# Recurrent scan re-cut from 16 to 28 segments per sequence, with token and state buffers handled per step instead of per pair of steps

A Trainium2 kernel in raw Bass, reviewed for correctness before it was run.

## The reference

~~~python
import numpy as np
import jax
import jax.numpy as jnp
def _softmax(x, axis=-1):
    return jax.nn.softmax(x, axis=axis)
def _gelu(x):
    return jax.nn.gelu(x, approximate=True)
def _silu(x):
    return jax.nn.silu(x)
def _sigmoid(x):
    return jax.nn.sigmoid(x)
def _layernorm(x, axis=-1, eps=1e-5):
    m = jnp.mean(x, axis=axis, keepdims=True)
    v = jnp.var(x, axis=axis, keepdims=True)
    return (x - m) / jnp.sqrt(v + eps)
def _scatter_add(tgt, idx, src, axis=0):
    return tgt.at[idx].add(src)
def _segment_sum(src, seg, n):
    return jax.ops.segment_sum(src, seg, n)
kernel_name = 'mk_conv_attn_hybrid_d2_conv_nhwc128_65abf6'
def setup_inputs(seed: int = 0):
    np.random.seed(seed)
    _w = jnp.asarray
    def _rec_inputs():
        import jax
        import jax.numpy as jnp
        _gk = jax.random.key(seed)
        x = -0.0002023 + 1 * jax.random.normal(jax.random.fold_in(_gk, 1), (16, 56, 56, 128), jnp.float32)
        return x
    x = _rec_inputs()
    def _L0_conv_setup():
        import jax, jax.numpy as jnp
        import numpy as np
        WS = 7
        DISP = WS // 2
        HEADS = 4
        HEAD_DIM = 32
        DIM = 128
        INNER = HEADS * HEAD_DIM
        B, H, W = (16, 56, 56)
        NW_H, NW_W = (H // WS, W // WS)
        def _create_mask(ws, disp, upper_lower, left_right):
            mask = np.zeros((ws * ws, ws * ws), dtype=np.float32)
            if upper_lower:
                mask[-disp * ws:, :-disp * ws] = -np.inf
                mask[:-disp * ws, -disp * ws:] = -np.inf
            if left_right:
                mask = mask.reshape(ws, ws, ws, ws)
                mask[:, -disp:, :, :-disp] = -np.inf
                mask[:, :-disp, :, -disp:] = -np.inf
                mask = mask.reshape(ws * ws, ws * ws)
            return mask
        _UL = _create_mask(WS, DISP, True, False)
        _LR = _create_mask(WS, DISP, False, True)
        _MASK_NP = np.zeros((NW_H * NW_W, WS * WS, WS * WS), dtype=np.float32)
        _MASK_NP[-NW_W:] += _UL
        _MASK_NP[NW_W - 1::NW_W] += _LR
        MASK = jnp.asarray(_MASK_NP)
        _idx = np.array([[x, y] for x in range(WS) for y in range(WS)])
        REL_IDX = jnp.asarray(_idx[None, :, :] - _idx[:, None, :] + WS - 1)
        key = jax.random.key(seed)
        k1, k2, k3, k4, k5 = jax.random.split(key, 5)
        return {'x': jax.random.normal(k1, (B, H, W, DIM), dtype=jnp.float32), 'w_qkv': jax.random.normal(k2, (DIM, 3 * INNER), dtype=jnp.float32) * DIM ** (-0.5), 'pos_emb': jax.random.normal(k3, (2 * WS - 1, 2 * WS - 1), dtype=jnp.float32), 'w_out': jax.random.normal(k4, (INNER, DIM), dtype=jnp.float32) * INNER ** (-0.5), 'b_out': jax.random.normal(k5, (DIM,), dtype=jnp.float32) * 0.01}
    _L0_conv_all = _L0_conv_setup()
    _L0_conv_in = {k: v for k, v in _L0_conv_all.items() if k in ('w_qkv', 'pos_emb', 'w_out', 'b_out', )}
    del _L0_conv_all
    def _L1_attn_setup():
        import jax, jax.numpy as jnp
        import numpy as np
        B, T, D = (4, 2048, 128)
        key = jax.random.key(seed)
        k1, k2, k3 = jax.random.split(key, 3)
        x = jax.random.normal(k1, (B, T, D), dtype=jnp.float32)
        lim = 1.0 / np.sqrt(D)
        W = jax.random.uniform(k2, (3 * D, D), dtype=jnp.float32, minval=-lim, maxval=lim)
        b = jax.random.uniform(k3, (3 * D,), dtype=jnp.float32, minval=-lim, maxval=lim)
        return {'x': x, 'W': W, 'b': b}
    _L1_attn_all = _L1_attn_setup()
    _L1_attn_in = {k: v for k, v in _L1_attn_all.items() if k in ('W', 'b', )}
    del _L1_attn_all
    def _L1_ffn_setup():
        import jax, jax.numpy as jnp
        import numpy as np
        BN_EPS = 1e-05
        key = jax.random.key(seed)
        k1, k2, k3 = jax.random.split(key, 3)
        B, T, I, H = (64, 2048, 128, 128)
        x = jax.random.normal(k1, (B, T, I), dtype=jnp.float32)
        W = jax.random.normal(k2, (H, I), dtype=jnp.float32) * (1.0 / np.sqrt(I))
        V = jnp.linalg.qr(jax.random.normal(k3, (H, H), dtype=jnp.float32))[0]
        gamma = jnp.ones((H,), dtype=jnp.float32)
        beta = jnp.zeros((H,), dtype=jnp.float32)
        return {'x': x, 'W': W, 'V': V, 'gamma': gamma, 'beta': beta}
    _L1_ffn_all = _L1_ffn_setup()
    _L1_ffn_in = {k: v for k, v in _L1_ffn_all.items() if k in ('W', 'V', 'gamma', 'beta', )}
    del _L1_ffn_all
    return {
        "x": x,
        "L0_conv_w_qkv": _L0_conv_in["w_qkv"],
        "L0_conv_pos_emb": _L0_conv_in["pos_emb"],
        "L0_conv_w_out": _L0_conv_in["w_out"],
        "L0_conv_b_out": _L0_conv_in["b_out"],
        "L1_attn_W": _L1_attn_in["W"],
        "L1_attn_b": _L1_attn_in["b"],
        "L1_ffn_W": _L1_ffn_in["W"],
        "L1_ffn_V": _L1_ffn_in["V"],
        "L1_ffn_gamma": _L1_ffn_in["gamma"],
        "L1_ffn_beta": _L1_ffn_in["beta"],
    }
def reference(x, L0_conv_w_qkv, L0_conv_pos_emb, L0_conv_w_out, L0_conv_b_out, L1_attn_W, L1_attn_b, L1_ffn_W, L1_ffn_V, L1_ffn_gamma, L1_ffn_beta):
    import jax
    import jax.numpy as jnp
    def _L0_conv_ref(x, w_qkv, pos_emb, w_out, b_out):
        import jax, jax.numpy as jnp
        import numpy as np
        WS = 7
        DISP = WS // 2
        HEADS = 4
        HEAD_DIM = 32
        DIM = 128
        INNER = HEADS * HEAD_DIM
        B, H, W = (16, 56, 56)
        NW_H, NW_W = (H // WS, W // WS)
        def _create_mask(ws, disp, upper_lower, left_right):
            mask = np.zeros((ws * ws, ws * ws), dtype=np.float32)
            if upper_lower:
                mask[-disp * ws:, :-disp * ws] = -np.inf
                mask[:-disp * ws, -disp * ws:] = -np.inf
            if left_right:
                mask = mask.reshape(ws, ws, ws, ws)
                mask[:, -disp:, :, :-disp] = -np.inf
                mask[:, :-disp, :, -disp:] = -np.inf
                mask = mask.reshape(ws * ws, ws * ws)
            return mask
        _UL = _create_mask(WS, DISP, True, False)
        _LR = _create_mask(WS, DISP, False, True)
        _MASK_NP = np.zeros((NW_H * NW_W, WS * WS, WS * WS), dtype=np.float32)
        _MASK_NP[-NW_W:] += _UL
        _MASK_NP[NW_W - 1::NW_W] += _LR
        MASK = jnp.asarray(_MASK_NP)
        _idx = np.array([[x, y] for x in range(WS) for y in range(WS)])
        REL_IDX = jnp.asarray(_idx[None, :, :] - _idx[:, None, :] + WS - 1)
        scale = HEAD_DIM ** (-0.5)
        x = jnp.roll(x, (-DISP, -DISP), axis=(1, 2))
        b = x.shape[0]
        qkv = x @ w_qkv
        q, k, v = jnp.split(qkv, 3, axis=-1)
        def to_windows(t):
            t = t.reshape(b, NW_H, WS, NW_W, WS, HEADS, HEAD_DIM)
            return t.transpose(0, 5, 1, 3, 2, 4, 6).reshape(b, HEADS, NW_H * NW_W, WS * WS, HEAD_DIM)
        q, k, v = (to_windows(q), to_windows(k), to_windows(v))
        dots = jnp.einsum('bhwid,bhwjd->bhwij', q, k) * scale
        bias = pos_emb[REL_IDX[:, :, 0], REL_IDX[:, :, 1]]
        dots = dots + bias[None, None, None] + MASK[None, None]
        attn = jax.nn.softmax(dots, axis=-1)
        out = jnp.einsum('bhwij,bhwjd->bhwid', attn, v)
        out = out.reshape(b, HEADS, NW_H, NW_W, WS, WS, HEAD_DIM)
        out = out.transpose(0, 2, 4, 3, 5, 1, 6).reshape(b, H, W, INNER)
        out = out @ w_out + b_out
        return jnp.roll(out, (DISP, DISP), axis=(1, 2))
    def _L1_attn_ref(x, W, b):
        import jax, jax.numpy as jnp
        import numpy as np
        B, T, D = (4, 2048, 128)
        Bx, Tx, Dx = x.shape
        qkv = (x @ W.T + b).reshape(Bx, Tx, 3, Dx)
        q, k, v = (qkv[:, :, 0], qkv[:, :, 1], qkv[:, :, 2])
        q = jax.nn.elu(q) + 1.0
        k = jax.nn.elu(k) + 1.0
        kv = jnp.einsum('bti,btj->btij', k, v)
        kv_cum = jnp.cumsum(kv, axis=1)
        k_cum = jnp.cumsum(k, axis=1)
        num = jnp.einsum('bti,btij->btj', q, kv_cum)
        den = jnp.einsum('bti,bti->bt', q, k_cum)[..., None] + 1e-06
        return num / den
    def _L1_ffn_ref(x, W, V, gamma, beta):
        import jax, jax.numpy as jnp
        import numpy as np
        BN_EPS = 1e-05
        B, T, H = (x.shape[0], x.shape[1], W.shape[0])
        Wx = jnp.einsum('bti,hi->bth', x, W)
        flat = Wx.reshape(B * T, H)
        mean = jnp.mean(flat, axis=0)
        var = jnp.var(flat, axis=0)
        Wx = ((flat - mean) * jax.lax.rsqrt(var + BN_EPS) * gamma + beta).reshape(B, T, H)
        Vt = V.T
        def step(yt, wx_t):
            yt = jax.nn.sigmoid(wx_t + yt @ Vt)
            return (yt, yt)
        y0 = jnp.zeros((B, H), dtype=Wx.dtype)
        _, ys = jax.lax.scan(step, y0, jnp.swapaxes(Wx, 0, 1))
        return jnp.swapaxes(ys, 0, 1)
    def _gn(v, G=32, eps=1e-5):
        B_, H_, W_, C_ = v.shape
        g = v.reshape(B_, H_, W_, G, C_ // G)
        m = jnp.mean(g, axis=(1, 2, 4), keepdims=True)
        s = jnp.var(g, axis=(1, 2, 4), keepdims=True)
        return ((g - m) / jnp.sqrt(s + eps)).reshape(v.shape)
    def _ln_c(v, eps=1e-6):
        m = jnp.mean(v, axis=-1, keepdims=True)
        s = jnp.var(v, axis=-1, keepdims=True)
        return (v - m) / jnp.sqrt(s + eps)
    def _ln_t(v, eps=1e-5):
        m = jnp.mean(v, axis=-1, keepdims=True)
        s = jnp.var(v, axis=-1, keepdims=True)
        return (v - m) / jnp.sqrt(s + eps)
    def _to_tokens(v):
        B_, H_, W_, C_ = v.shape
        return v.reshape(B_, H_ * W_, C_)
    def _from_tokens(t, like):
        return t.reshape(like.shape)
    x = x + _L0_conv_ref(_gn(x), L0_conv_w_qkv, L0_conv_pos_emb, L0_conv_w_out, L0_conv_b_out)
    t = _to_tokens(x)
    t = t + _L1_attn_ref(_ln_t(t), L1_attn_W, L1_attn_b)
    t = t + _L1_ffn_ref(_ln_t(t), L1_ffn_W, L1_ffn_V, L1_ffn_gamma, L1_ffn_beta)
    x = _from_tokens(t, x)
    return x
_drawn_inputs = setup_inputs
def setup_inputs(seed=0):
    import zlib
    import numpy as np
    out = dict(_drawn_inputs(seed))
    spreads = {'L1_ffn_gamma': (1.0, 0.594), 'L1_ffn_beta': (0.0, 0.469)}
    factors = {'L0_conv_b_out': 5.829}
    for name, (base, spread) in spreads.items():
        noise = np.random.default_rng([zlib.crc32(name.encode()), seed]).standard_normal(out[name].shape)
        drawn = base * np.exp(spread * noise) if base else spread * noise
        out[name] = jnp.asarray(drawn.astype(out[name].dtype))
    for name, factor in factors.items():
        out[name] = (out[name] * factor).astype(out[name].dtype)
    return out
~~~

## The kernel before

This version passed the check below.

Parts that the change does not touch are left out, as marked.

~~~python
from contextlib import ExitStack
import concourse.bass as bass
from concourse import mybir
F32 = mybir.dt.float32
ALU = mybir.AluOpType
ACT = mybir.ActivationFunctionType
AX = mybir.AxisListType
B, H, W, C = 16, 56, 56, 128
T = H * W
WS, DISP = 7, 3
HEADS, HD = 4, 32
WIN = WS * WS
NWR = H // WS
NWC = W // WS
ROWTOK = WS * W
NU = B * NWR
WPAD = 64
GROUP = 4
GN_EPS, LN_EPS, BN_EPS, DEN_EPS = 1e-5, 1e-5, 1e-5, 1e-6
CH = 112
NTILE = 4
SEGP = 128
SEGS = 16
STEPS = T // SEGS
COLS = B * SEGS
HALF = COLS // 2
SQ = 32
QUADS = C // SQ
NB = COLS // SQ
SF = SQ + 1
WARM = 12
AGREE = 5e-7
def at_least(eng, sem, value):
    if not isinstance(value, int) or value > 0:
        eng.wait_ge(sem, value)
def pipeline(step, first, last, unroll, following, join, prepare):
    for n in range(first, last):
        def other():
            if n in prepare or n >= join:
                next(following)
        step(n, n % unroll, other)
# ... lines 42 to 45 left out
def inside(n, count):
    return not isinstance(n, int) or 0 <= n < count
def build(nc, x_cm, x_tok, w_qkv, bias_d, w_out, b_out, attn_wt, attn_b, ffn_w, ffn_wt, ffn_vt, gamma, beta,
          ident_d, shift_mask_d, masks_d, group_d, own_d, out, agree=AGREE):
    x1 = nc.dram_tensor("x1", (B, T, C), F32, kind="Internal").ap()
    t2 = nc.dram_tensor("t2", (C, STEPS, NB, SF), F32, kind="Internal").ap()
    top = ExitStack()
    def sb(name, shape, stack=top):
        return stack.enter_context(nc.sbuf_tensor("k_" + name, shape, F32))
    psum = top.enter_context(nc.psum_tensor("k_psum", [128, 8 * 512], F32))
# ... lines 56 to 60 left out
    flag = top.enter_context(nc.sbuf_tensor("k_flag", [1, 1], mybir.dt.int32))
    signals = {label: top.enter_context(nc.semaphore(f"sc_{label}")) for label in SCAN_SIGNALS}
    ffn = Recurrence(nc, top, t2, ident, ones, exponent, gram, bank)
    with ExitStack() as ctx:
# ... lines 65 to 73 left out
        with nc.If(again > 0):
            with nc.Fori(0, SEGS - 1):
                hand_over(nc, ffn.start, ffn.final)
                clear(nc, signals)
                with nc.Block() as block:
                    scan(nc, block, t2, out, MAIN_PLAN, ffn, signals, ident, bank)
    top.close()
def window_attention(nc, x_cm, x_tok, x1, w_qkv, w_out, b_out, shift_mask_d, position_d, ident_d, group_d, own_d,
                     ident, ones, exponent, psum, bank, ctx, block, linear, ffn):
    local = ExitStack()
    if True:
        def sb(name, shape):
            return local.enter_context(nc.sbuf_tensor("wa_" + name, shape, F32))
        def sem(name):
            return ctx.enter_context(nc.semaphore(name))
        S = 4
        XS = 16
        AHEAD = 15
        STATS = 11
        PAIRS = NWC // 2
        EDGE = WS - DISP
        LANES = WPAD + WIN
# ... lines 96 to 99 left out
        position = sb("position", [128, WIN])
        shift_mask = sb("shift_mask", [128, 2 * PAIRS, WIN])
        bias = sb("bias", [128, 2, PAIRS, 2, WIN])
        xT = sb("xT", [128, XS, ROWTOK])
        stats = sb("stats", [128, 2, NWR, 6])
# ... lines 105 to 115 left out
        spare = sb("spare", [1, 1])
        prob = sb("prob", [128, S, 2, PAIRS, 2, WPAD])
        peak = sb("peak", [128, S, PAIRS * HEADS])
        total = sb("total", [128, S, PAIRS * HEADS])
# ... lines 120 to 160 left out
        STORES = {wr: len(place(wr)) for wr in range(NWR)}
# ... lines 162 to 168 left out
        JOIN = NU - 3
        FILL = 4
        if True:
            @block.sync
            def _(sp):
# ... lines 174 to 178 left out
                def load_tokens(n, k):
# ... lines 180 to 182 left out
                    tiles = tiles_in(k)
                    sp.dma_start(xw[:, k % S, 0:tiles.stop - tiles.start, :], x_tok[n // 2, :, tiles, :]).then_inc(t_loaded[k % S], 16)
                def store(n, k):
                    if not inside(n, NU):
                        return
                    sp.wait_ge(summed, n + 1)
                    wr, k = k % NWR, k % S
                    for t, tiles, token, p, q in place(wr):
                        dst = x1[n // NWR, token:token + tiles * (q - p), :].rearrange("(a p) c -> p a c", p=q - p)
                        sp.dma_start(dst, y[p:q, k, t:t + tiles, :]).then_inc(stored[k], 16)
                for n in range(0, NWR, 2):
                    load_channels(n, n)
# ... lines 195 to 209 left out
            def _(pe):
# ... lines 211 to 214 left out
                def group_moments(n, k):
# ... lines 216 to 222 left out
                    if inside(n, NU):
                        pe.wait_ge(q_out, n + 1)
                    nc.tensor.matmul(b_group, group[:, :], spread[:, ((k + 2) // NWR) % 2, :], start=True, stop=True).then_inc(group_ready, 1)
                    if m == 0:
                        keep_warm(10)
                def queries(n, k):
                    if inside(n, NU):
                        at_least(pe, q_out, n)
                        if k % NWR == NWR - 1 and inside(n + 1, NU):
                            pe.wait_ge(group_out, (n + 1) // NWR + 1)
                        nc.tensor.matmul(b_q[:, 0:ROWTOK], wqkv[:, 0:C], xn[:, k % S, :, 0:WIN], start=True, stop=True).then_inc(q_ready, 1)
                def keys(n, k):
                    if inside(n, NU):
# ... lines 236 to 239 left out
                        at_least(pe, k_out, n)
                        nc.tensor.matmul(b_k[:, 0:ROWTOK], wqkv[:, C:2 * C], xn[:, k % S, :, 0:WIN], start=True, stop=True).then_inc(k_ready, 1)
                def values(n, k):
                    if not inside(n, NU):
# ... lines 244 to 326 left out
            def _(dve):
# ... lines 328 to 345 left out
                def aggregate(n, k):
# ... lines 347 to 355 left out
                    nc.vector.scalar_tensor_tensor(spread[:, i, 2:3], spread[:, i, 1:2], spread[:, i, 1:2], spread[:, i, 2:3],
                                                   ALU.mult, ALU.add).then_inc(spread_out, 1)
                def group_variance(n, k):
                    if k % NWR != NWR - 2 or not inside(n + 2, NU):
# ... lines 360 to 365 left out
                    nc.vector.scalar_tensor_tensor(variance[:, i, 0:1], grouped[:, i, 0:1], grouped[:, i, 1:2], grouped[:, i, 2:3],
                                                   ALU.mult, ALU.add).then_inc(var_out, 1)
                    dve.wait_ge(var_out, m + 1)
                    nc.vector.tensor_scalar(variance[:, i, 1:2], variance[:, i, 0:1], 0.0, GN_EPS, ALU.max, ALU.add).then_inc(var_kept, 1)
                def add_up(n, k):
                    if inside(n, NU):
                        dve.wait_ge(raised, n + 1)
                        nc.vector.tensor_reduce(total[:, k % S, :], softmax_view(prob, k % S), AX.X, ALU.add).then_inc(totalled, 1)
                def invert(n, k):
                    if inside(n, NU):
                        dve.wait_ge(totalled, n + 1)
                        at_least(dve, weighted, n - S + 1)
                        nc.vector.reciprocal(inv[:, k % S, :], total[:, k % S, :]).then_inc(inverted, 1)
                def residual(n, k):
                    if not inside(n, NU):
                        return
# ... lines 382 to 386 left out
                    nc.vector.tensor_tensor(y[:, k, 0:count].rearrange("p a b -> p (a b)"), b_y[0:CH, 0:count * C],
                                            xb[:, k, 0:count].rearrange("p a b -> p (a b)"), ALU.add).then_inc(summed, 1)
                def values_out(n, k):
                    if not inside(n, NU):
# ... lines 391 to 400 left out
                def add_bias(n, k):
# ... lines 402 to 405 left out
                    nc.vector.tensor_tensor(prob[:, k % S].rearrange("p a b c d -> p a (b c) d")[:, :, :, 0:WIN],
                                            b_s[:, :, 0:ROWTOK].rearrange("p a (b c) -> p a b c", c=WIN),
                                            bias[:, int(k % NWR == NWR - 1)].rearrange("p a b c -> p (a b) c").unsqueeze(1).broadcast_to([128, 2, 2 * PAIRS, WIN]),
                                            ALU.add).then_inc(biased, 1)
                def find_peak(n, k):
                    if inside(n, NU):
# ... lines 412 to 502 left out
            def _(pool):
# ... lines 504 to 518 left out
                def normalise(n, k):
# ... lines 520 to 526 left out
                    nc.gpsimd.tensor_scalar(xn[:, k % S, :, 0:WIN], xT[:, k % XS, :].rearrange("p (w t) -> p w t", w=NWC),
                                            rstd[:, i, :], shift[:, i, :], ALU.mult, ALU.add).then_inc(normed, 1)
                def lower(n, k):
                    if inside(n, NU):
# ... lines 531 to 540 left out
                def keep_tokens(n, k):
# ... lines 542 to 549 left out
                    nc.gpsimd.tensor_tensor(xb[:, k, 0:count], xw[:, k, 0:count], bout[:, :].unsqueeze(1).broadcast_to([CH, count, C]),
                                            ALU.add).then_inc(x_kept, 1)
                def step(n, k, other):
                    root(n, k)
# ... lines 554 to 565 left out
def linear_attention(nc, ctx, x1, t2, attn_wt, attn_b, masks_d, ident, ones, exponent, gram, bank,
                     ffn, signals, ffn_data):
    if True:
        def sb(name, shape):
            return ctx.enter_context(nc.sbuf_tensor("la_" + name, shape, F32))
        def sem(name):
            return ctx.enter_context(nc.semaphore(name))
        E = C + 1
        P = 128
        UNITS = B * T // (2 * P)
        CHUNKS = 2 * UNITS
        S = 4
        XS = 8
        AHEAD = 7
        ROWS = UNITS + AHEAD
# ... lines 581 to 647 left out
        EARLY = -(-EARLY_BLOCKS * SQ * STEPS // (2 * P))
        EARLY_AT = EARLY + 14
        if True:
# ... lines 651 to 688 left out
            def tensor(pe, released):
                pe.wait_ge(consts, 48)
                nc.tensor.matmul(b_gram[:, 0:3 * C], ones[:, :], raw[:, :], start=True, stop=True).then_inc(summed, 1)
                yield
                pe.wait_ge(folded, 1)
                yield
                def turn_tokens(n):
                    if not inside(n, UNITS):
                        return
# ... lines 698 to 701 left out
                    for a in range(2):
                        mm = nc.tensor.transpose(b_u[:, a * P:(a + 1) * P], u[:, n % S, a, :], ident[:, :])
                    mm.then_inc(u_turned, 1)
                def queries_and_keys(n):
                    if not inside(n, UNITS):
# ... lines 707 to 744 left out
                def outer(n, a):
# ... lines 746 to 756 left out
                    nc.tensor.matmul(b_kv[:, 0:E], kt[part, n % S, a, :], ve[part, n % S, a, :], start=fresh, stop=True,
                                     skip_group_check=True).then_inc(kv_ready, 1)
                def numerators(n):
                    if not inside(n, UNITS):
# ... lines 761 to 806 left out
            def scalar(act):
# ... lines 808 to 810 left out
                def turned_out(n):
                    if not inside(n, UNITS):
                        return
                    act.wait_ge(u_turned, n + 1)
                    at_least(act, qk_ready, n - S + 1)
                    at_least(act, v_ready, n - S + 1)
                    nc.scalar.activation(uT[:, n % S, :], b_u[:, 0:2 * P], ACT.Identity, bias=plus_one[:, 0:1]).then_inc(u_out, 1)
                def exps(n):
                    if not inside(n, UNITS):
# ... lines 820 to 836 left out
                def keep_state(n, a):
# ... lines 838 to 841 left out
                    at_least(act, num_ready, (c + 1 - S) // 2 + 1)
                    nc.scalar.activation(state[:, (c + 1) % S, :], b_kv[:, 0:E], ACT.Copy).then_inc(kept, 1)
                def scale_tokens(n):
                    if not inside(n, UNITS):
# ... lines 846 to 863 left out
            def gpsimd(pool):
# ... lines 865 to 867 left out
                def statistics(n):
# ... lines 869 to 873 left out
                    nc.gpsimd.tensor_scalar(spread[:, used], mv[:, n % S].rearrange("p l a m -> p (l a) m")[:, used, 1], LN_EPS, None,
                                            ALU.add).then_inc(spread_out, 1)
                    pool.wait_ge(spread_out, n + 1)
                    at_least(pool, normed, min(UNITS, n - S + 1))
# ... lines 878 to 880 left out
                def remember(n):
                    if inside(n, UNITS):
                        pool.wait_ge(rooted, n + AHEAD + 1)
                        nc.gpsimd.tensor_copy(tn[:, n % XS, :, :, SQ], rstd[:, (n + AHEAD) % S, 2:4].unsqueeze(2).broadcast_to([P, 2, QUADS])).then_inc(tabled, 1)
                for n in steps:
                    statistics(n + 3)
# ... lines 887 to 891 left out
            def vector(dve):
                dve.wait_ge(summed, 1)
                nc.vector.tensor_copy(fold[:, :], b_gram[:, 0:3 * C]).then_inc(summed_out, 1)
                yield
# ... lines 896 to 909 left out
                link(nc.vector.tensor_tensor(fold[:, :], bias[:, :], fold[:, :], ALU.subtract))
                nc.vector.scalar_tensor_tensor(wt[:, :], fold[:, :], 1.0 / C, raw[:, :], ALU.mult, ALU.add).then_inc(folded, 1)
                yield
                def normalise(n):
# ... lines 914 to 945 left out
                def denominators(n):
                    if inside(n, UNITS):
                        dve.wait_ge(num_ready, n + 1)
                        nc.vector.tensor_scalar(den[:, :, :], quotient_bank(n)[:, 0:2 * E].rearrange("p (a b) -> p a b", a=2)[:, :, C:E],
                                                DEN_EPS, None, ALU.add).then_inc(den_ready, 1)
                def measure(n):
                    if not inside(n, ROWS):
# ... lines 953 to 957 left out
                    for which, m in ((0, n), (1, n - AHEAD)):
                        if inside(m, UNITS):
                            for a in range(2):
                                tokens = tn[:, m % XS, a, :, 0:SQ] if which else xc[:, m % XS, a, :]
                                last = nc.vector.bn_stats(stats[:, n % S, which, a, :], tokens)
                    last.then_inc(measured, 1)
# ... lines 964 to 977 left out
                def attend(n):
                    if inside(n, UNITS):
# ... lines 980 to 983 left out
                        for a in range(2):
                            last = nc.vector.scalar_tensor_tensor(tn[:, n % XS, a, :, 0:SQ], quads(held[:, a * E:a * E + C]), rden[:, a, :],
                                                                  quads(xc[:, n % XS, a, :]), ALU.mult, ALU.add)
                        last.then_inc(attended, 1)
                for n in steps:
# ... lines 989 to 1003 left out
                at_least(dve, counted, n - S + 1)
                nc.vector.tensor_scalar(quads(u2[:, n % S, 1, 0:C]), tn[:, n % XS, 1, :, 0:SQ], rstd[:, row, 3:4], None, ALU.mult).then_inc(half_scaled, 1)
                dve.wait_ge(counted, UNITS)
                nc.vector.tensor_scalar(gram[:, :], b_gram[:, 0:E], 1.0 / (B * T), None, ALU.mult).then_inc(gram_done, 1)
        return dict(sync=sync, tensor=tensor, vector=vector, scalar=scalar, gpsimd=gpsimd, summed_out=summed_out)
class Recurrence:
    def __init__(self, nc, ctx, t2, ident, ones, exponent, gram, bank):
        def sem(name):
            return ctx.enter_context(nc.semaphore("sc_" + name))
# ... lines 1013 to 1017 left out
        self.links = 0
    def allocate(self, ctx):
        nc = self.nc
        def sb(name, shape):
            return ctx.enter_context(nc.sbuf_tensor("sc_" + name, shape, F32))
        self.w, self.wT, self.vT, self.cT = sb("w", [128, C]), sb("wT", [128, C]), sb("vT", [128, C]), sb("cT", [128, C])
        self.gb = sb("gb", [128, 2])
        self.scaled, self.fT, self.prod = sb("scaled", [128, C]), sb("fT", [128, C]), sb("prod", [128, C])
        self.cols = sb("cols", [128, 9])
        self.bn_rstd = sb("bn_rstd", [128, 1])
        self.gap = sb("gap", [128, B, SEGS - 1])
        self.worst, self.worst_row, self.flag_f = sb("worst", [128, 1]), sb("worst_row", [1, 128]), sb("flag_f", [1, 1])
        self.shift_bn = self.cols[:, 6:7]
        self.start, self.final = sb("start", [128, COLS]), sb("final", [128, COLS])
        self.tiles = dict(tb=sb("tb", [C, 4, LONGEST, NB, SF]), ub=sb("ub", [C, 2, LONGEST, NB, SQ]),
                          ob=sb("ob", [C, KEPT_TILES, LONGEST, COLS]), uT=sb("uT", [C, U_PAIRS, 2, COLS]), y=sb("y", [C, Y_PAIRS, 2, COLS]))
    def link(self, dve, ins):
        self.links += 1
        ins.then_inc(self.chain, 1)
        dve.wait_ge(self.chain, self.links)
    def load_weights(self, sp, ffn_w, ffn_wt, ffn_vt, gamma, beta):
        sp.dma_start(self.w[:, :], ffn_w).then_inc(self.consts, 16)
        sp.dma_start(self.wT[:, :], ffn_wt).then_inc(self.consts, 16)
        sp.dma_start(self.vT[:, :], ffn_vt).then_inc(self.consts, 16)
        sp.dma_start(self.gb[:, 0:1], gamma.rearrange("(p a) -> p a", a=1)).then_inc(self.consts, 16)
        sp.dma_start(self.gb[:, 1:2], beta.rearrange("(p a) -> p a", a=1)).then_inc(self.consts, 16)
    def keep_warm(self, count):
        for _ in range(count):
            self.nc.tensor.matmul(self.bank[6][:, 0:C], self.ones[:, :], self.ones[:, :], start=True, stop=True)
    def try_sigmoid(self, act):
        self.nc.scalar.activation(self.flag_f[:, :], self.ones[0:1, 0:1], ACT.Sigmoid)
    def load_warm(self, sp, tiles, signals, j, blocks):
        s, size, _ = WARM_PLAN[j]
        sp.dma_start(tiles["tb"][:, j, 0:size, blocks, :], self.t2[:, s:s + size, blocks, :]).then_inc(signals[f"loaded{j}"], 16)
    def load_early(self, sp, tiles, signals, j):
        self.load_warm(sp, tiles, signals, j, slice(0, EARLY_BLOCKS))
    def load_late(self, sp, tiles, signals, j):
        self.load_warm(sp, tiles, signals, j, slice(EARLY_BLOCKS, NB))
    def scale_tile(self, tiles, j, blocks, tile, slot):
        s, size, _ = tile
        count = blocks.stop - blocks.start
        return self.nc.gpsimd.tensor_tensor(tiles["ub"][:, slot, 0:size, blocks, :], tiles["tb"][:, j % 4, 0:size, blocks, 0:SQ],
                                            tiles["tb"][:, j % 4, 0:size, blocks, SQ:SF].broadcast_to([C, size, count, SQ]), ALU.mult)
    def scale_early(self, pool, tiles, signals, j):
        pool.wait_ge(signals[f"loaded{j}"], 16)
        self.scale_tile(tiles, j, slice(0, EARLY_BLOCKS), WARM_PLAN[j], j)
    def state(self, t):
        return self.tiles["y"][:, t // 2 % Y_PAIRS, t % 2, :]
    def sum_weights(self, pe, sums):
        pe.wait_ge(self.consts, 80)
        self.nc.tensor.matmul(sums[:, 0:C], self.ones[:, :], self.wT[:, :], start=True, stop=True).then_inc(self.pchain, 1)
    def centre_weights(self, dve, sums):
        nc, cols = self.nc, self.cols
        dve.wait_ge(self.consts, 80)
        dve.wait_ge(self.pchain, 1)
        self.link(dve, nc.vector.scalar_tensor_tensor(self.cT[:, :], sums[:, 0:C], -1.0 / C, self.wT[:, :], ALU.mult, ALU.add))
        self.link(dve, nc.vector.tensor_reduce(cols[:, 7:8], self.w[:, :], AX.X, ALU.add))
        self.link(dve, nc.vector.tensor_scalar(cols[:, 8:9], cols[:, 7:8], 1.0 / C, None, ALU.mult))
        self.link(dve, nc.vector.tensor_scalar(self.w[:, :], self.w[:, :], cols[:, 8:9], None, ALU.subtract))
    def begin(self, dve):
        self.link(dve, self.nc.vector.memset(self.start[:, :], 0.5))
    def normalise_weights(self, block):
        nc, cols, bank, gram = self.nc, self.cols, self.bank, self.gram
        E = C + 1
# ... lines 1082 to 1084 left out
        def _(dve):
            dve.wait_ge(self.pchain, 2)
            self.link(dve, nc.vector.tensor_scalar(lowered, bank[0][:, C:E], -1.0, None, ALU.mult))
            self.link(dve, nc.vector.tensor_tensor(self.prod[:, :], bank[0][:, 0:C], self.w[:, :], ALU.mult))
            self.link(dve, nc.vector.tensor_reduce(spread, self.prod[:, :], AX.X, ALU.add))
            self.link(dve, nc.vector.scalar_tensor_tensor(var, bank[0][:, C:E], lowered, spread, ALU.mult, ALU.add))
            self.link(dve, nc.vector.tensor_scalar(root, var, 0.0, BN_EPS, ALU.max, ALU.add))
            counts["root"] = self.links
            dve.wait_ge(self.rooted, 1)
# ... lines 1094 to 1096 left out
            dve.wait_ge(self.pchain, 3)
            nc.vector.tensor_copy(self.fT[:, :], bank[1][:, 0:C]).then_inc(self.ready, 1)
            nc.vector.scalar_tensor_tensor(self.shift_bn, scale, lowered, self.gb[:, 1:2], ALU.mult, ALU.add).then_inc(self.ready, 1)
        @block.gpsimd
        def _(pool):
# ... lines 1102 to 1104 left out
        def _(pe):
            self.keep_warm(3)
            pe.wait_ge(self.gram_done, 1)
            nc.tensor.matmul(bank[0][:, 0:E], self.cT[:, :], gram[:, :], start=True, stop=True).then_inc(self.pchain, 1)
            self.keep_warm(9)
            pe.wait_ge(self.chain, counts["scaled"])
            nc.tensor.transpose(bank[1][:, 0:C], self.scaled[:, :], self.ident[:, :]).then_inc(self.pchain, 1)
    def measure_gap(self, states):
        ends = states.rearrange("p (b c) -> p b c", b=B)[:, :, 0:SEGS - 1]
        begins = self.start[:, :].rearrange("p (b c) -> p b c", b=B)[:, :, 1:SEGS]
        return self.nc.vector.tensor_tensor(self.gap[:, :, :], ends, begins, ALU.subtract)
    def compare(self, block, bank, final_out, flag, agree):
# ... lines 1117 to 1119 left out
        def _(dve):
# ... lines 1121 to 1130 left out
            link(nc.vector.tensor_reduce(worst_row[:, 0:1], bank[0][0:1, 0:128], AX.X, ALU.min))
            link(nc.vector.tensor_scalar(flag_f[:, :], worst_row[:, 0:1], -1.0, 1.0, ALU.mult, ALU.add))
            link(nc.vector.tensor_copy(flag[:, :], flag_f[:, :]))
            nc.vector.tensor_copy(self.final[:, :], self.state(WARM + STEPS - 1))
        @block.tensor
        def _(pe):
            pe.wait_ge(self.compared, 3)
            nc.tensor.transpose(bank[0][0:1, 0:128], worst[:, :], self.ident[:, :]).then_inc(self.worst_turned, 1)
def hand_over(nc, start, final):
    with nc.Block() as block:
        @block.vector
        def _(dve):
            begins = start[:, :].rearrange("p (b c) -> p b c", b=B)
            ends = final[:, :].rearrange("p (b c) -> p b c", b=B)
            nc.vector.tensor_copy(begins[:, :, 1:SEGS], ends[:, :, 0:SEGS - 1])
            nc.vector.memset(begins[:, :, 0:1], 0.0)
SCAN_SIGNALS = ["loaded0", "loaded1", "loaded2", "loaded3", "stored0", "stored1", "stored2", "u_made", "u_turned", "w_done",
                "v_done0", "v_done1", "y_made0", "y_made1", "y_turned", "summed", "pool_summed", "handed", "final_out"]
WARM_PLAN = [(STEPS - WARM, 2, False), (STEPS - WARM + 2, 4, False), (STEPS - WARM + 6, 6, False)]
MAIN_PLAN = [(0, 4, True), (4, 8, True)] + [(12 + 10 * j, 10, True) for j in range(17)] + [(182, 8, True), (190, 4, True), (194, 2, True)]
FULL_PLAN = WARM_PLAN + MAIN_PLAN
LONGEST = 10
KEPT_TILES = 3
U_PAIRS = 4
Y_PAIRS = 3
EARLY_BLOCKS = 7
def clear(nc, signals):
    with nc.Block() as block:
        @block.gpsimd
        def _(pool):
            for semaphore in signals.values():
                pool.sem_clear(semaphore)
def scan(nc, block, t2, out, plan, ffn, signals, ident, bank):
    tiles, start, final = ffn.tiles, ffn.start, ffn.final
    tb, ub, ob, uT, y = (tiles[label] for label in ("tb", "ub", "ob", "uT", "y"))
    loaded = [signals[f"loaded{i}"] for i in range(4)]
    stored = [signals[f"stored{i}"] for i in range(KEPT_TILES)]
    v_done = [signals[f"v_done{i}"] for i in range(2)]
    y_made = [signals[f"y_made{i}"] for i in range(2)]
    u_made, u_turned, w_done, y_turned, summed, pool_summed, handed, final_out = (
        signals[label] for label in ("u_made", "u_turned", "w_done", "y_turned", "summed", "pool_summed", "handed", "final_out"))
    b_state = [[bank[2 * h + i] for i in range(2)] for h in range(2)]
    b_y = bank[4:6]
    TILES = len(plan)
    where = [(j, i) for j in range(TILES) for i in range(0, plan[j][1], 2)]
    PAIRS = len(where)
    NT = 2 * PAIRS
    FIRST = sum(not kept for _, _, kept in plan)
    pairs_to = [sum(size for _, size, _ in plan[0:j]) // 2 for j in range(TILES + 1)]
    WARM_PAIRS = pairs_to[FIRST]
    WARMED = 2 * WARM_PAIRS
    def by_pool(j):
        return plan[j][1] // 2 if FIRST <= j < TILES - 2 else 0
    def loads(j):
        return 16 * sum(2 if i < FIRST else 1 for i in range(j % 4, j + 1, 4))
    def stores(j):
        return 16 * len(range(FIRST + (j - FIRST) % KEPT_TILES, j, KEPT_TILES))
    def pool_sums(j):
        return sum(by_pool(i) > 0 for i in range(FIRST, j))
    def vector_sums(j):
        return sum(plan[i][1] // 2 - by_pool(i) for i in range(FIRST, j))
    def slot(j):
        return (j - FIRST) % KEPT_TILES
    def half(h):
        return slice(h * HALF, (h + 1) * HALF)
    @block.sync
    def _(sp):
        def store(j):
            s, size, _ = plan[j]
            sp.wait_ge(summed, vector_sums(j + 1))
            at_least(sp, pool_summed, pool_sums(j + 1))
            sp.dma_start(out[:, s:s + size, :, :].rearrange("p s b r -> p s (b r)"), ob[:, slot(j), 0:size, :]).then_inc(stored[slot(j)], 16)
        def load(j):
            if j < FIRST:
                return
            s, size, _ = plan[j]
            if j >= 4:
                sp.wait_ge(u_made, j - 3)
            sp.dma_start(tb[:, j % 4, 0:size, :, :], t2[:, s:s + size, :, :]).then_inc(loaded[j % 4], 16)
        for j in range(TILES + 4):
            if inside(j - 4, TILES) and j - 4 >= FIRST:
                store(j - 4)
            if inside(j, TILES):
                load(j)
        for k in range(KEPT_TILES):
            sp.wait_ge(stored[k], 16 * len(range(FIRST + k, TILES, KEPT_TILES)))
    @block.gpsimd
    def _(pool):
        def scale(j):
            if not inside(j, TILES):
                return
            pool.wait_ge(loaded[j % 4], loads(j))
            if j >= 2:
                pool.wait_ge(u_turned, pairs_to[j - 1])
            blocks = slice(EARLY_BLOCKS, NB) if j < 2 and FIRST else slice(0, NB)
            ffn.scale_tile(tiles, j, blocks, plan[j], j % 2).then_inc(u_made, 1)
        def residual(j):
            if not inside(j, TILES) or not by_pool(j):
                return
            pool.wait_ge(y_turned, pairs_to[j] + by_pool(j) - WARM_PAIRS)
            size = 2 * by_pool(j)
            kept = ob[:, slot(j), 0:size, :].rearrange("p s (b r) -> p s b r", b=NB)
            nc.gpsimd.tensor_tensor(kept, kept, tb[:, j % 4, 0:size, :, 0:SQ], ALU.add).then_inc(pool_summed, 1)
        for j in range(TILES + 2):
            scale(j)
            residual(j - 2)
    @block.tensor
    def _(pe):
        def input_part(t, h):
            if not inside(t, NT):
                return
            if t == 0:
                pe.wait_ge(ffn.ready, 1)
            pe.wait_ge(u_turned, t // 2 + 1)
            at_least(pe, y_made[h], t - 1)
            nc.tensor.matmul(b_state[h][t % 2][:, 0:HALF], ffn.fT[:, :], uT[:, t // 2 % U_PAIRS, t % 2, half(h)],
                             start=True, stop=False).then_inc(w_done, 1)
        def state_part(t, h):
            if not inside(t, NT):
                return
            at_least(pe, y_made[h], t)
            if t > 0 and t == WARMED:
                pe.wait_ge(handed, 1)
            before = start[:, half(h)] if t in (0, WARMED) else ffn.state(t - 1)[:, half(h)]
            nc.tensor.matmul(b_state[h][t % 2][:, 0:HALF], ffn.vT[:, :], before, start=False, stop=True).then_inc(v_done[h], 1)
        for t in range(-1, NT):
            for h in range(2):
                state_part(t, h)
                input_part(t + 1, h)
    @block.vector
    def _(dve):
        def turn_tokens(p):
            if not inside(p, PAIRS):
                return
            j, i = where[p]
            dve.wait_ge(u_made, j + 1)
            at_least(dve, w_done, 4 * (p - U_PAIRS + 1))
            nc.vector.transpose(uT[:, p % U_PAIRS].rearrange("p s c -> p (s c)"),
                                ub[:, j % 2, i:i + 2].rearrange("p s b r -> p (s b r)")).then_inc(u_turned, 1)
        def hand(p):
            if p != 1 or not WARMED:
                return
            begins = start[:, :].rearrange("p (b c) -> p b c", b=B)
            for h in range(2):
                dve.wait_ge(v_done[h], 1)
            nc.vector.memset(begins[:, :, 0:1], 0.0).then_inc(handed, 1)
        def turn_states(p):
            if not inside(p, PAIRS) or p < WARM_PAIRS:
                return
            j, i = where[p]
            for h in range(2):
                dve.wait_ge(y_made[h], 2 * p + 2)
            at_least(dve, stored[slot(j)], stores(j))
            states = y[:, p % Y_PAIRS].rearrange("p s c -> p (s c)")
            if i < 2 * by_pool(j):
                nc.vector.transpose(ob[:, slot(j), i:i + 2, :].rearrange("p s c -> p (s c)"), states).then_inc(y_turned, 1)
            else:
                nc.vector.transpose(b_y[p % 2], states).then_inc(y_turned, 1)
        def residual(p):
            if not inside(p, PAIRS) or p < WARM_PAIRS:
                return
            j, i = where[p]
            if i < 2 * by_pool(j):
                return
            dve.wait_ge(y_turned, p - WARM_PAIRS + 1)
            nc.vector.tensor_tensor(ob[:, slot(j), i:i + 2, :].rearrange("p s (b r) -> p (s b) r", b=NB),
                                    b_y[p % 2].rearrange("p (s r) -> p s r", r=SQ),
                                    tb[:, j % 4, i:i + 2, :, 0:SQ].rearrange("p s b r -> p (s b) r"), ALU.add).then_inc(summed, 1)
        for p in range(-3, PAIRS + 1):
            hand(p)
            turn_states(p - 1)
            if p == PAIRS:
                if FIRST:
                    ffn.measure_gap(ffn.state(NT - 1)).then_inc(final_out, 1)
                else:
                    nc.vector.tensor_copy(final[:, :], ffn.state(NT - 1)).then_inc(final_out, 1)
            turn_tokens(p + 3)
            residual(p - 1)
    @block.scalar
    def _(act):
        act.wait_ge(ffn.ready, 2)
        for t in range(NT):
            for h in range(2):
                act.wait_ge(v_done[h], t + 1)
                p = t // 2 - Y_PAIRS
                at_least(act, y_turned, p - WARM_PAIRS + 1)
                if t + 1 == WARMED:
                    begins = start[:, half(h)].rearrange("p (b c) -> p b c", c=SEGS)
                    ends = b_state[h][t % 2][:, 0:HALF].rearrange("p (b c) -> p b c", c=SEGS)
                    nc.scalar.activation(begins[:, :, 1:SEGS], ends[:, :, 0:SEGS - 1], ACT.Sigmoid, bias=ffn.shift_bn).then_inc(y_made[h], 1)
                else:
                    nc.scalar.activation(ffn.state(t)[:, half(h)], b_state[h][t % 2][:, 0:HALF], ACT.Sigmoid, bias=ffn.shift_bn).then_inc(y_made[h], 1)
_DATA = ["x_cm", "x_tok", "L0_conv_w_qkv", "position", "L0_conv_w_out", "L0_conv_b_out", "attn_wt", "L1_attn_b",
         "L1_ffn_W", "ffn_wt", "ffn_vt", "L1_ffn_gamma", "L1_ffn_beta"]
_CONSTS = ["ident", "shift_mask", "masks", "group", "own"]
def constants():
    import numpy as np
    f = np.float32
    lane = np.arange(128)
    r, c = np.arange(WIN) // WS, np.arange(WIN) % WS
    far = f(-1e30)
    upper = np.where((r[:, None] >= WS - DISP) != (r[None] >= WS - DISP), far, f(0))
    left = np.where((c[:, None] >= WS - DISP) != (c[None] >= WS - DISP), far, f(0))
    shift_mask = np.zeros((128, 2, NWC, WIN), f)
    for start in (0, WPAD):
# ... lines 1336 to 1359 left out
def kernel(**inputs):
# ... lines 1361 to 1371 left out
    for name in _DATA + _CONSTS:
        arrays[f"in_{name}"] = data[name]
        args.append(nc.dram_tensor(f"in_{name}", data[name].shape, F32, kind="ExternalInput").ap())
    out = nc.dram_tensor("out", (C, STEPS, NB, SQ), F32, kind="ExternalOutput").ap()
    build(nc, *args, out)
    result = run_bass_kernel_spmd(nc, [arrays], core_ids=[0])
    squares = result.results[0]["out"].reshape(QUADS, SQ, STEPS, NB, SQ)
    return np.ascontiguousarray(squares.transpose(3, 1, 2, 0, 4)).reshape(B, H, W, C)
~~~

## The change

The recurrent FFN scan is a serial chain, so its length is set by steps per segment. Going from 16 to 28 segments per sequence shortens the main pass from 196 steps to 112 and widens each step from 256 to 448 columns. Two 448-column steps no longer fit one PSUM bank, so transposes, state slots and residual adds now work one step at a time, in rings of five. The tile plans, the longest tile and the block count loaded early are rescaled to the new shape.

~~~diff
--- before.py
+++ after.py
@@ -19,9 +19,9 @@
 GN_EPS, LN_EPS, BN_EPS, DEN_EPS = 1e-5, 1e-5, 1e-5, 1e-6
 CH = 112
 NTILE = 4
 SEGP = 128
-SEGS = 16
+SEGS = 28
 STEPS = T // SEGS
 COLS = B * SEGS
 HALF = COLS // 2
 SQ = 32
@@ -1029,9 +1029,9 @@
         self.worst, self.worst_row, self.flag_f = sb("worst", [128, 1]), sb("worst_row", [1, 128]), sb("flag_f", [1, 1])
         self.shift_bn = self.cols[:, 6:7]
         self.start, self.final = sb("start", [128, COLS]), sb("final", [128, COLS])
         self.tiles = dict(tb=sb("tb", [C, 4, LONGEST, NB, SF]), ub=sb("ub", [C, 2, LONGEST, NB, SQ]),
-                          ob=sb("ob", [C, KEPT_TILES, LONGEST, COLS]), uT=sb("uT", [C, U_PAIRS, 2, COLS]), y=sb("y", [C, Y_PAIRS, 2, COLS]))
+                          ob=sb("ob", [C, KEPT_TILES, LONGEST, COLS]), uT=sb("uT", [C, U_STEPS, COLS]), y=sb("y", [C, Y_STEPS, COLS]))
     def link(self, dve, ins):
         self.links += 1
         ins.then_inc(self.chain, 1)
         dve.wait_ge(self.chain, self.links)
@@ -1061,9 +1061,9 @@
     def scale_early(self, pool, tiles, signals, j):
         pool.wait_ge(signals[f"loaded{j}"], 16)
         self.scale_tile(tiles, j, slice(0, EARLY_BLOCKS), WARM_PLAN[j], j)
     def state(self, t):
-        return self.tiles["y"][:, t // 2 % Y_PAIRS, t % 2, :]
+        return self.tiles["y"][:, t % Y_STEPS, :]
     def sum_weights(self, pe, sums):
         pe.wait_ge(self.consts, 80)
         self.nc.tensor.matmul(sums[:, 0:C], self.ones[:, :], self.wT[:, :], start=True, stop=True).then_inc(self.pchain, 1)
     def centre_weights(self, dve, sums):
@@ -1146,15 +1146,15 @@
             nc.vector.memset(begins[:, :, 0:1], 0.0)
 SCAN_SIGNALS = ["loaded0", "loaded1", "loaded2", "loaded3", "stored0", "stored1", "stored2", "u_made", "u_turned", "w_done",
                 "v_done0", "v_done1", "y_made0", "y_made1", "y_turned", "summed", "pool_summed", "handed", "final_out"]
 WARM_PLAN = [(STEPS - WARM, 2, False), (STEPS - WARM + 2, 4, False), (STEPS - WARM + 6, 6, False)]
-MAIN_PLAN = [(0, 4, True), (4, 8, True)] + [(12 + 10 * j, 10, True) for j in range(17)] + [(182, 8, True), (190, 4, True), (194, 2, True)]
+MAIN_PLAN = [(0, 2, True), (2, 4, True)] + [(6 + 6 * j, 6, True) for j in range(16)] + [(102, 5, True), (107, 3, True), (110, 2, True)]
 FULL_PLAN = WARM_PLAN + MAIN_PLAN
-LONGEST = 10
+LONGEST = 6
 KEPT_TILES = 3
-U_PAIRS = 4
-Y_PAIRS = 3
-EARLY_BLOCKS = 7
+U_STEPS = 5
+Y_STEPS = 5
+EARLY_BLOCKS = 12
 def clear(nc, signals):
     with nc.Block() as block:
         @block.gpsimd
         def _(pool):
@@ -1171,15 +1171,13 @@
         signals[label] for label in ("u_made", "u_turned", "w_done", "y_turned", "summed", "pool_summed", "handed", "final_out"))
     b_state = [[bank[2 * h + i] for i in range(2)] for h in range(2)]
     b_y = bank[4:6]
     TILES = len(plan)
-    where = [(j, i) for j in range(TILES) for i in range(0, plan[j][1], 2)]
-    PAIRS = len(where)
-    NT = 2 * PAIRS
+    where = [(j, i) for j in range(TILES) for i in range(plan[j][1])]
+    NT = len(where)
     FIRST = sum(not kept for _, _, kept in plan)
-    pairs_to = [sum(size for _, size, _ in plan[0:j]) // 2 for j in range(TILES + 1)]
-    WARM_PAIRS = pairs_to[FIRST]
-    WARMED = 2 * WARM_PAIRS
+    steps_to = [sum(size for _, size, _ in plan[0:j]) for j in range(TILES + 1)]
+    WARMED = steps_to[FIRST]
     def by_pool(j):
         return plan[j][1] // 2 if FIRST <= j < TILES - 2 else 0
     def loads(j):
         return 16 * sum(2 if i < FIRST else 1 for i in range(j % 4, j + 1, 4))
@@ -1187,9 +1185,9 @@
         return 16 * len(range(FIRST + (j - FIRST) % KEPT_TILES, j, KEPT_TILES))
     def pool_sums(j):
         return sum(by_pool(i) > 0 for i in range(FIRST, j))
     def vector_sums(j):
-        return sum(plan[i][1] // 2 - by_pool(i) for i in range(FIRST, j))
+        return sum(plan[i][1] - by_pool(i) for i in range(FIRST, j))
     def slot(j):
         return (j - FIRST) % KEPT_TILES
     def half(h):
         return slice(h * HALF, (h + 1) * HALF)
@@ -1220,16 +1218,16 @@
             if not inside(j, TILES):
                 return
             pool.wait_ge(loaded[j % 4], loads(j))
             if j >= 2:
-                pool.wait_ge(u_turned, pairs_to[j - 1])
+                pool.wait_ge(u_turned, steps_to[j - 1])
             blocks = slice(EARLY_BLOCKS, NB) if j < 2 and FIRST else slice(0, NB)
             ffn.scale_tile(tiles, j, blocks, plan[j], j % 2).then_inc(u_made, 1)
         def residual(j):
             if not inside(j, TILES) or not by_pool(j):
                 return
-            pool.wait_ge(y_turned, pairs_to[j] + by_pool(j) - WARM_PAIRS)
-            size = 2 * by_pool(j)
+            pool.wait_ge(y_turned, steps_to[j] + by_pool(j) - WARMED)
+            size = by_pool(j)
             kept = ob[:, slot(j), 0:size, :].rearrange("p s (b r) -> p s b r", b=NB)
             nc.gpsimd.tensor_tensor(kept, kept, tb[:, j % 4, 0:size, :, 0:SQ], ALU.add).then_inc(pool_summed, 1)
         for j in range(TILES + 2):
             scale(j)
@@ -1240,11 +1238,11 @@
             if not inside(t, NT):
                 return
             if t == 0:
                 pe.wait_ge(ffn.ready, 1)
-            pe.wait_ge(u_turned, t // 2 + 1)
+            pe.wait_ge(u_turned, t + 1)
             at_least(pe, y_made[h], t - 1)
-            nc.tensor.matmul(b_state[h][t % 2][:, 0:HALF], ffn.fT[:, :], uT[:, t // 2 % U_PAIRS, t % 2, half(h)],
+            nc.tensor.matmul(b_state[h][t % 2][:, 0:HALF], ffn.fT[:, :], uT[:, t % U_STEPS, half(h)],
                              start=True, stop=False).then_inc(w_done, 1)
         def state_part(t, h):
             if not inside(t, NT):
                 return
@@ -1258,63 +1256,60 @@
                 state_part(t, h)
                 input_part(t + 1, h)
     @block.vector
     def _(dve):
-        def turn_tokens(p):
-            if not inside(p, PAIRS):
+        def turn_tokens(t):
+            if not inside(t, NT):
                 return
-            j, i = where[p]
+            j, i = where[t]
             dve.wait_ge(u_made, j + 1)
-            at_least(dve, w_done, 4 * (p - U_PAIRS + 1))
-            nc.vector.transpose(uT[:, p % U_PAIRS].rearrange("p s c -> p (s c)"),
-                                ub[:, j % 2, i:i + 2].rearrange("p s b r -> p (s b r)")).then_inc(u_turned, 1)
-        def hand(p):
-            if p != 1 or not WARMED:
+            at_least(dve, w_done, 2 * (t - U_STEPS + 1))
+            nc.vector.transpose(uT[:, t % U_STEPS, :], ub[:, j % 2, i].rearrange("p b r -> p (b r)")).then_inc(u_turned, 1)
+        def hand(t):
+            if t != 2 or not WARMED:
                 return
             begins = start[:, :].rearrange("p (b c) -> p b c", b=B)
             for h in range(2):
                 dve.wait_ge(v_done[h], 1)
             nc.vector.memset(begins[:, :, 0:1], 0.0).then_inc(handed, 1)
-        def turn_states(p):
-            if not inside(p, PAIRS) or p < WARM_PAIRS:
+        def turn_states(t):
+            if not inside(t, NT) or t < WARMED:
                 return
-            j, i = where[p]
+            j, i = where[t]
             for h in range(2):
-                dve.wait_ge(y_made[h], 2 * p + 2)
+                dve.wait_ge(y_made[h], t + 1)
             at_least(dve, stored[slot(j)], stores(j))
-            states = y[:, p % Y_PAIRS].rearrange("p s c -> p (s c)")
-            if i < 2 * by_pool(j):
-                nc.vector.transpose(ob[:, slot(j), i:i + 2, :].rearrange("p s c -> p (s c)"), states).then_inc(y_turned, 1)
+            if i < by_pool(j):
+                nc.vector.transpose(ob[:, slot(j), i, :], ffn.state(t)).then_inc(y_turned, 1)
             else:
-                nc.vector.transpose(b_y[p % 2], states).then_inc(y_turned, 1)
-        def residual(p):
-            if not inside(p, PAIRS) or p < WARM_PAIRS:
+                nc.vector.transpose(b_y[t % 2][:, 0:COLS], ffn.state(t)).then_inc(y_turned, 1)
+        def residual(t):
+            if not inside(t, NT) or t < WARMED:
                 return
-            j, i = where[p]
-            if i < 2 * by_pool(j):
+            j, i = where[t]
+            if i < by_pool(j):
                 return
-            dve.wait_ge(y_turned, p - WARM_PAIRS + 1)
-            nc.vector.tensor_tensor(ob[:, slot(j), i:i + 2, :].rearrange("p s (b r) -> p (s b) r", b=NB),
-                                    b_y[p % 2].rearrange("p (s r) -> p s r", r=SQ),
-                                    tb[:, j % 4, i:i + 2, :, 0:SQ].rearrange("p s b r -> p (s b) r"), ALU.add).then_inc(summed, 1)
-        for p in range(-3, PAIRS + 1):
-            hand(p)
-            turn_states(p - 1)
-            if p == PAIRS:
+            dve.wait_ge(y_turned, t - WARMED + 1)
+            nc.vector.tensor_tensor(ob[:, slot(j), i, :].rearrange("p (b r) -> p b r", b=NB),
+                                    b_y[t % 2][:, 0:COLS].rearrange("p (b r) -> p b r", r=SQ),
+                                    tb[:, j % 4, i, :, 0:SQ], ALU.add).then_inc(summed, 1)
+        for t in range(-4, NT + 1):
+            hand(t)
+            turn_states(t - 1)
+            if t == NT:
                 if FIRST:
                     ffn.measure_gap(ffn.state(NT - 1)).then_inc(final_out, 1)
                 else:
                     nc.vector.tensor_copy(final[:, :], ffn.state(NT - 1)).then_inc(final_out, 1)
-            turn_tokens(p + 3)
-            residual(p - 1)
+            turn_tokens(t + 4)
+            residual(t - 1)
     @block.scalar
     def _(act):
         act.wait_ge(ffn.ready, 2)
         for t in range(NT):
             for h in range(2):
                 act.wait_ge(v_done[h], t + 1)
-                p = t // 2 - Y_PAIRS
-                at_least(act, y_turned, p - WARM_PAIRS + 1)
+                at_least(act, y_turned, t - Y_STEPS - WARMED + 1)
                 if t + 1 == WARMED:
                     begins = start[:, half(h)].rearrange("p (b c) -> p b c", c=SEGS)
                     ends = b_state[h][t % 2][:, 0:HALF].rearrange("p (b c) -> p b c", c=SEGS)
                     nc.scalar.activation(begins[:, :, 1:SEGS], ends[:, :, 0:SEGS - 1], ACT.Sigmoid, bias=ffn.shift_bn).then_inc(y_made[h], 1)
~~~

## The check

The check is the build for the chip, then a run in the instruction-level simulator with its race detector on. The run must end, and the outputs must be finite and agree with the reference within bounds. The ways it can end:

A. it passes
B. a data race: two accesses to the same memory (SBUF, PSUM or DRAM) that nothing orders, a PSUM bank conflict among them
C. a semaphore race: a wait that different increments can meet, or an increment or clear that is not ordered with a wait and can change what the wait sees
D. deadlock or hang: instructions wait on each other for ever, whether the build finds the cycle, the simulator stops, or the run times out
E. NaN or inf turns up in an output or on the way
F. wrong values: finite, but they differ from the reference by more than the check allows
G. a read of memory that was never written or still holds another tile's data, or an access out of bounds
H. the build refuses the kernel: no space, an operand or instruction that the hardware rules do not allow, or a check of the builder such as low-precision accumulation
I. the chip stops the program with an error

## The review, before the run

**Shapes.** STEPS = 3136/28 = 112, COLS = 448, HALF = 224 (eight whole batches of 28), NB = 14. `MAIN_PLAN` covers 0–2, 2–6, 6–102, 102–107, 107–110 and 110–112. `WARM_PLAN` covers 100–112. No tile exceeds LONGEST = 6. State matmuls write 224 fp32 and `b_y[t % 2][:, 0:COLS]` holds 448, both within the 512 fp32 of a bank. The 448-wide transposes are 14 whole 32-column blocks.

**`uT` ring.** `turn_tokens(t)` waits `w_done` ≥ 2(t−4). Two `input_part` calls per step make that exactly the completion of step t−5, the slot's last reader. PE waits `u_turned` ≥ t+1.

**`y` ring.** ACT waits `y_turned` ≥ t−5−WARMED+1, so the transpose of the slot's old state is done. PE's read of that half is covered by `v_done[h]` ≥ t+1. Step 11 goes to `start`, and `state(11)` is never read.

**State banks.** `input_part` waits `y_made[h]` ≥ t−1, which is ACT's read of step t−2 in the same bank. This is unchanged.

**Pool/Vector split.** `by_pool` still returns `plan[j][1] // 2`. It used to count pairs, so it meant a whole tile; now it means half a tile. Every kept tile except the last two therefore mixes both paths.
- A six-step tile gives Pool rows 0:3 and Vector rows 3:6 of one `ob` slot, which are disjoint.
- `pool_summed` rises once per tile. `summed` rises by `plan[i][1] - by_pool(i)`, matching `vector_sums`. The five-step tile splits 2/3.
- Pool waits `steps_to[j] + by_pool(j) - WARMED`, exactly its own rows.
- `stored` is waited before either branch of `turn_states`, so the Vector writes to `ob` are covered too.

**`b_y`.** The RAW is waited through `y_turned`. The rewrite two steps later is on the same in-order engine, a pattern the old tail (three pairs) already used. These banks are now used soon after warm-up, but DVE has by then seen `y_made`, which follows earlier PE and ACT work.

**`tb` and `ub`.** `store(j-4)` precedes `load(j)` on SP and waits for both kinds of sum. `load(j)` also waits for `scale(j-4)`. `scale(j)` waits `steps_to[j-1]`, meaning tile j−2 has left the `ub` slot.

**Deadlock.** DVE first needs tile j at iteration steps_to[j]−4. `scale(j)` needs `load(j)`, hence Vector's last residual of tile j−4, issued at iteration steps_to[j−3]. The three tiles between hold at least 14 steps in the full plan (tiles 4–6 hold 16, tiles 20–22 hold 14), so the residual comes first. `residual(j-3)` on Pool, which sits before `scale(j)`, needs only states already turned. `hand(2)` waits only for PE step 0, and PE needs `handed` at step 12.

**Table written by linear attention.** The store code is not shown and must cut 128-token chunks at column borders. 128m mod 112 is a multiple of 16 up to 96, so every chunk spans exactly two columns. Even code limited to two pieces would hold. Early blocks are 12·32·112 = 43008 tokens = 168 units exactly, so unit 168 starts in block 12 and does not touch the early read.

**Hand-over and numerics.** `start`, `gap` and the ACT views split on SEGS correctly. Twelve warm steps with slope at most 1/4 and V orthogonal leave a discrepancy bounded near 3e-7 in norm, under AGREE; a failed comparison would run the correcting loop.

**SBUF.** Scan tiles grow from 107,776 to 116,032 bytes per partition; `gap`, `start` and `final` add 2,304. The rise is 10,560 bytes against about 208 KiB usable (the Trainium skill, SBUF page). Rough sizes for the linear-attention buffers, about 65 KB, leave room, but not all allocations are visible. This deserves the least trust, with the unshown `t2` store next.

Chances: A 0.83, B 0.04, C 0.01, D 0.03, E 0.01, F 0.03, G 0.01, H 0.04, I 0.00.

Forecast: A.

## The result

The version failed with a data race.

~~~text
RaceCondition: Single-core race (core 0)
WRITE(k_psum) without proper synchronization with prior op READ(k_psum) which is DVE instruction #4326, but this WRITE is only synchronized with DVE instructions through #4325.
Prior Instruction I-40614 : DVE TensorTensor wait:S[sc_y_turned]>=6 out=[dt.float32@sc_ob_set+4032:[[8064, 128], [1, 448]]] in=[dt.float32@k_psum_set+2560:[[4096, 128], [1, 448]], dt.float32@sc_tb_set+1386:[[11088, 128], [33, 14], [1, 32]]] op=AluOpType.add  update:S[sc_summed]++1
Current Instruction I-40635 : DVE StreamTranspose wait:S[sc_y_made1]>=22 out=[dt.float32@k_psum_set+2560:[[4096, 128], [1, 448]]] in=[dt.float32@sc_y_set+448:[[2240, 128], [1, 448]]]  update:S[sc_y_turned]++1
~~~

## The repair

A later version passed the same check. Against the failing version:

~~~diff
--- before.py
+++ after.py
@@ -1181,18 +1181,20 @@
         return plan[j][1] // 2 if FIRST <= j < TILES - 2 else 0
     def loads(j):
         return 16 * sum(2 if i < FIRST else 1 for i in range(j % 4, j + 1, 4))
     def stores(j):
         return 16 * len(range(FIRST + (j - FIRST) % KEPT_TILES, j, KEPT_TILES))
     def pool_sums(j):
         return sum(by_pool(i) > 0 for i in range(FIRST, j))
     def vector_sums(j):
         return sum(plan[i][1] - by_pool(i) for i in range(FIRST, j))
+    def vector_steps(t):
+        return sum(i >= by_pool(j) for j, i in where[WARMED:max(WARMED, t)])
     def slot(j):
         return (j - FIRST) % KEPT_TILES
     def half(h):
         return slice(h * HALF, (h + 1) * HALF)
     @block.sync
     def _(sp):
         def store(j):
             s, size, _ = plan[j]
             sp.wait_ge(summed, vector_sums(j + 1))
@@ -1275,18 +1277,19 @@
             if not inside(t, NT) or t < WARMED:
                 return
             j, i = where[t]
             for h in range(2):
                 dve.wait_ge(y_made[h], t + 1)
             at_least(dve, stored[slot(j)], stores(j))
             if i < by_pool(j):
                 nc.vector.transpose(ob[:, slot(j), i, :], ffn.state(t)).then_inc(y_turned, 1)
             else:
+                at_least(dve, summed, vector_steps(t - 1))
                 nc.vector.transpose(b_y[t % 2][:, 0:COLS], ffn.state(t)).then_inc(y_turned, 1)
         def residual(t):
             if not inside(t, NT) or t < WARMED:
                 return
             j, i = where[t]
             if i < by_pool(j):
                 return
             dve.wait_ge(y_turned, t - WARMED + 1)
             nc.vector.tensor_tensor(ob[:, slot(j), i, :].rearrange("p (b r) -> p b r", b=NB),
~~~

## Which parts matter

Each of these was run through the same check:

- only the part of the repair at lines 1190 to 1190 (from `def slot(j):`) of the failing version: failed with a data race, as before

## Why

The race is on `b_y[1]`. Offset 2560 is 5 × 512, so the memory is `bank[5]`, and `b_y = bank[4:6]`. WARMED is 12.

**The two instructions.** The reader waits `sc_y_turned` ≥ 6. In `dve.wait_ge(y_turned, t - WARMED + 1)` that gives t = 17. Its `ob` offset 4032 is 9 × 448, slot 1 row 3, which is step 3 of tile 4 (steps 14–17, `by_pool` 2).

The writer waits `sc_y_made1` ≥ 22, which is t = 21. It is step 3 of tile 5 (steps 18–23, `by_pool` 3), the first Vector-path step of that tile. Both steps are odd, so both use `b_y[1]`.

**What used to order them.** `turn_states` never waits for the residual that last read its `b_y` bank. The order came as a side effect. `residual(t-1)` waits on `y_turned` for transpose t−1, which DVE issues after `residual(t-2)`. The message counts DVE "through" an instruction number, so that wait covers `residual(t-2)` as well.

This holds only if a Vector-path residual runs between the two uses. In the old version Pool took whole tiles and Vector only the last two, so its three pairs were consecutive.

**What the change broke.** `by_pool` still returns `plan[j][1] // 2`, but now counts steps. Each kept tile except the last two starts with Pool steps and ends with Vector steps. For steps 18, 19 and 20, `residual` returns at `if i < by_pool(j):` before its wait on `y_turned`. No self-wait separates `residual(17)` from transpose 21.

**What order remains.**
- Transpose 21 waits `y_made[1]` ≥ 22, hence `v_done[1]` ≥ 22, hence `state_part(21, 1)`.
- PE issues that after `input_part(22, 0)`, which waited `u_turned` ≥ 23, the increment of `turn_tokens(22)`.
- In DVE's iteration 18, `turn_tokens(22)` comes directly before `residual(17)`.

These are #4325 and #4326: the order stops one instruction short. ACT's own `y_turned` wait for t = 21 is ≥ 5, transpose 16, and reaches less far. For tile 5, `stores(5)` is 0, so `stored` adds nothing.

**Where else.** Tile 3 to tile 4 is safe: step 13 used `b_y[1]`, and `residual(16)` waits on transpose 16 before step 17 reuses it. Between two six-step tiles the last Vector step is t and the next is t+4, with the same parity, so by the code the hole recurs there. Only the first occurrence is shown by the run.

**The repair.** `at_least(dve, summed, vector_steps(t - 1))` stands before the transpose into `b_y`. `vector_steps(t - 1)` counts Vector residuals in steps WARMED to t−2. For t = 21 those are 13, 16 and 17, so DVE waits `summed` ≥ 3, and the third increment is `residual(17)`'s completion.

That is a real wait on the reader, so it cures the missing order. It cannot stall on itself: `residual(t-2)` is issued two loop trips before transpose t.

The definition of `vector_steps` alone changes no instruction, and the run with only that part failed as before. The wait line does the work and needs the definition. Moving the `y_turned` wait above the early return in `residual` should also cover it by the same reasoning (not run).

## On a chip

Harm on a chip is unlikely, though nothing shown measures it. The Trainium skill, VectorE page, says VectorE drains its pipe after each op (though an op that is not held can start earlier), and that one intervening DVE op removes the stale read it measured between consecutive unsynchronised ops; here, by the code, six DVE transposes lie between reader and writer. That measurement was of a read after a write, not of this write after a read.

## The review in hindsight

The review put 0.04 on B. The step that went wrong is "The rewrite two steps later is on the same in-order engine, a pattern the old tail (three pairs) already used."

It took program order on one engine as enough, and the old tail as the same pattern. Neither was checked against the waits. In the old tail the middle pair's residual waited on `y_turned`, and that wait ordered the rewrite after the first pair's read.

The review had itself noted that every kept tile except the last two now mixes both paths, with Pool rows first. Following that into `residual` shows the early return at `if i < by_pool(j):` standing before the `y_turned` wait, so that wait disappears for three steps in a row. The rewrite is then four steps later, not two. Listing the waits DVE passes between `residual(17)` and transpose 21 would have shown that none reaches `residual(17)`.

The remaining ring, count and deadlock checks are not contradicted by the run. The SBUF doubt was not the cause: the failing version reached the simulator.

## What to carry to other kernels

When a buffer is rewritten by the engine that last read it, find the semaphore wait or explicit drain that proves the read has completed; the race detector here did not accept program order on one engine. If that proof is a side effect of a wait in a neighbouring step, check every path that skips the step. When work that ran as one contiguous stretch is split into alternating stretches, redo the check at each seam with the real step numbers and the buffer parity.
